# Two conditioned self-attention layers with normalisation, gating and residual output

A Trainium2 kernel in raw Bass, and a series of changes to it. Each change is traced through the code, then its result is given.

The kernel runs two attention layers over batch elements taken in pairs, the first over 8 heads of width 64 and the second over 16 heads of width 32. Each layer is one block of engine programs: SP moves data, PE multiplies and transposes, the vector engine normalises and reduces, ACT evaluates functions and evacuates PSUM, and Pool computes inverse roots and low parts. The operands of the projections are kept as high and low float32r parts, so one projection takes three matmuls for each 128-row chunk. Input rows sit in a ring of three slots, and eight PSUM banks are shared out by fixed numbers such as `QK_BANKS`. Order between engines within a block comes from counting semaphores, where `seq(per, pair, k)` gives the value that a wait needs in a given pair.

## The inputs

The reference program's inputs, by name, type and shape:

~~~text
x: float32 [64, 128, 512]
cond_2048: float32 [64, 1024]
mask_BxSx1_fk1: float32 [64, 128, 1]
mask_BxS_ff1: float32 [64, 128]
L0_cond_ln_w: float32 [512]
L0_cond_ln_b: float32 [512]
L0_cond_Wq: float32 [512, 512]
L0_cond_bq: float32 [512]
L0_cond_Wk: float32 [512, 512]
L0_cond_bk: float32 [512]
L0_cond_Wv: float32 [512, 512]
L0_cond_bv: float32 [512]
L0_cond_W_emb: float32 [1024, 1024]
L0_cond_b_emb: float32 [1024]
L0_cond_ln2_w: float32 [512]
L0_cond_ln2_b: float32 [512]
L0_cond_W_out: float32 [512, 512]
L0_cond_b_out: float32 [512]
L1_cond_norm_w: float32 [512]
L1_cond_norm_b: float32 [512]
L1_cond_q_w: float32 [512, 512]
L1_cond_q_b: float32 [512]
L1_cond_k_w: float32 [512, 512]
L1_cond_k_b: float32 [512]
L1_cond_v_w: float32 [512, 512]
L1_cond_v_b: float32 [512]
L1_cond_emb_w: float32 [1024, 1024]
L1_cond_emb_b: float32 [1024]
L1_cond_sb_norm_w: float32 [512]
L1_cond_sb_norm_b: float32 [512]
L1_cond_out_w: float32 [512, 512]
L1_cond_out_b: float32 [512]
~~~

## The kernel

This version passes the check below. Parts that the changes do not touch are left out, as marked.

~~~python
from contextlib import ExitStack
import concourse.bass as bass
from concourse import mybir
F32 = mybir.dt.float32
F32R = mybir.dt.float32r
ALU = mybir.AluOpType
ACT = mybir.ActivationFunctionType
AX_X = mybir.AxisListType.X
P = 128
PAIR = 2
RING = 3
RB = 64
BIG = -1000000.0
EPS = 1e-5
ROW_MASK = 96
ROW_SHIFT = 98
K_SCORE = 98
K_SHIFTED = 99
def seq(per, pair, k):
    return pair * per + k
def f32(ap):
    return ap.bitcast(F32)
def build(nc, T, out):
    x_d, cond_d = T["x"], T["cond_2048"]
    B, S, D = x_d.shape
    TE = cond_d.shape[1]
    NP = B // PAIR
    C = D // P
    H0, H1 = 8, 16
    HC = H1 // C
    D0, D1 = D // H0, D // H1
    KE = TE // P
    assert S == P and D1 == 32 and D0 == 64 and NP > 4
    x1_d = nc.dram_tensor("x_between_layers", [B, S, D], F32).ap()
    mask_d = nc.dram_tensor("mask_parts", [2, B, S], F32).ap()
    root = ExitStack()
    with root:
        def sem(name):
            return root.enter_context(nc.semaphore(name))
        def sb(ctx, name, shape, dt=F32):
            return ctx.enter_context(nc.sbuf_tensor(name, shape, dt))
        ps = [root.enter_context(nc.psum_tensor(f"bank{i}", [P, 512], F32)) for i in range(8)]
# ... lines 43 to 64 left out
        def vcol(name, c):
            r = vec_rows[name][0] + c
            return vec[:, r:r + 1]
# ... lines 68 to 86 left out
def setup_common(nc, T, sem, sb, ps, ident, ones, half_gain, half_shift, vec, vec_rows, n_vec, vcol,
                 mask_col, mask_hi, mask_lo, mask_d, eps, neg_half, B, D, C, KE):
    with ExitStack() as ctx:
# ... lines 90 to 118 left out
        def _(sp):
            for dst, src in loads:
                sp.dma_start(dst, src).then_inc(small_in, 16)
            for n, name in enumerate(("L0_cond_W_emb", "L1_cond_emb_w")):
                sp.dma_start(w_emb[n][:], T[name].rearrange("(k p) n -> p k n", p=P)).then_inc(emb_in[n], 16)
# ... lines 124 to 128 left out
        def _(pool):
            nc.gpsimd.memset(ident[:], 0.0).then_inc(zeroed, 1)
            pool.wait_ge(zeroed, 1)
            nc.gpsimd.affine_select(out=ident[:], in_=ident[:], compare_op=ALU.not_equal, fill=1.0, base=0,
                                    pattern=[[-1, P]], channel_multiplier=1).then_inc(ident_ready, 1)
            nc.gpsimd.memset(eps[:], EPS)
            nc.gpsimd.memset(neg_half[:], -0.5)
            nc.gpsimd.memset(f32(ones[:]), 1.0).then_inc(consts_ready, 1)
        @block.scalar
        def _(act):
            act.wait_ge(small_in, 16 * len(loads))
            nc.scalar.activation(cond_tanh[:], cond[:], ACT.Tanh, scale=0.5).then_inc(tanh_ready, 1)
            act.wait_ge(vec_ps, 1)
            nc.scalar.activation(vec[:, 0:n_vec], ps[0][:, 0:n_vec], ACT.Copy).then_inc(vec_ready, 1)
            act.wait_ge(mask_ps, 1)
            nc.scalar.activation(mask_col[:], ps[1][:, 0:2 * B].rearrange("p (l b) -> p l b", l=2), ACT.Copy)
            act.wait_ge(cond_ps, 1)
            nc.scalar.activation(cond_T[:], ps[2][:, 0:KE * B].rearrange("p (k b) -> p k b", k=KE),
                                 ACT.Copy).then_inc(cond_ready, 1)
# ... lines 148 to 190 left out
        def _(pe):
# ... lines 192 to 203 left out
            for n in range(2):
# ... lines 205 to 209 left out
                last.then_inc(emb_ps, 1)
def setup_weights(nc, layer, mats, lnw, lnb, T, sem, sb, ps, w_hi, w_lo, bias_rows, vec, vec_rows, vcol, D, C,
                  key_bias=None, qk_bias=None):
    with ExitStack() as ctx:
# ... lines 214 to 226 left out
        def _(sp):
            for n, (w, b) in enumerate(mats):
                sp.dma_start(bias_in[:, n, :], T[b].rearrange("(o d) -> o d", o=1)).then_inc(bias_loaded, 16)
            for n, (w, b) in enumerate(mats):
                sp.dma_start(raw[n][:], T[w].rearrange("(c p) n -> p c n", p=P)).then_inc(raw_in[n], 16)
        @block.gpsimd
        def _(pool):
            nc.gpsimd.memset(f32(bias_rows[:]), 0.0).then_inc(cleared, 1)
            if key_bias is not None:
                nc.gpsimd.memset(f32(key_bias[:]), 0.0).then_inc(cleared, 1)
                pool.wait_ge(cleared, 2)
                nc.gpsimd.memset(f32(key_bias[64:65, :]), 1.0)
                nc.gpsimd.memset(f32(key_bias[96:97, :]), 1.0).then_inc(cleared, 1)
# ... lines 240 to 253 left out
        @block.scalar
        def _(act):
            for n in range(4):
                act.wait_ge(folded, n + 1)
                nc.scalar.activation(w_hi[:, n], raw[n][:], ACT.Copy).then_inc(split, 1)
        @block.vector
        def _(dve):
# ... lines 261 to 263 left out
            for n in range(4):
# ... lines 265 to 269 left out
                else:
# ... lines 271 to 278 left out
                    done += 1
                    dve.wait_ge(bias_step, done)
                    nc.vector.tensor_copy(hi, bias_f[:, n, :]).then_inc(bias_step, 1)
                    done += 1
                    dve.wait_ge(bias_step, done)
                    nc.vector.tensor_tensor(lo, bias_f[:, n, :], f32(hi), ALU.subtract)
                for c in range(C):
# ... lines 286 to 292 left out
                nc.vector.tensor_tensor(w_lo[:, n], raw[n][:], f32(w_hi[:, n]), ALU.subtract)
def project_rows(nc, w_hi, w_lo, m, a_hi, a_lo, b, bank, C, ones, bias):
    yield nc.tensor.matmul(bank[:, :], ones[:], bias, start=True, stop=False)
    for c in range(C):
        yield nc.tensor.matmul(bank[:, :], a_hi[:, c, b, :], w_hi[:, m, c, :], start=False, stop=False)
        yield nc.tensor.matmul(bank[:, :], a_lo[:, c, b, :], w_hi[:, m, c, :], start=False, stop=False)
        yield nc.tensor.matmul(bank[:, :], a_hi[:, c, b, :], w_lo[:, m, c, :], start=False, stop=(c == C - 1))
def project_features(nc, w_hi, w_lo, m, f, a_hi, a_lo, dst, C, first):
    fs = slice(f * P, (f + 1) * P)
    for c in range(C):
        nc.tensor.matmul(dst, w_hi[:, m, c, fs], a_hi[:, c], start=(first and c == 0), stop=False)
        nc.tensor.matmul(dst, w_hi[:, m, c, fs], a_lo[:, c], start=False, stop=False)
        last = nc.tensor.matmul(dst, w_lo[:, m, c, fs], a_hi[:, c], start=False, stop=(c == C - 1))
    return last
def run(steps):
    last = None
    for last in steps:
        pass
    return last
def bodies(eng, NP, body):
    body(0, True, True, False)
    with eng.Fori(1, NP - 2) as i:
        body(i, False, True, False)
    body(NP - 2, False, False, False)
    body(NP - 1, False, False, True)
def layer0(nc, ctx, sem, sb, ps, x_d, x1_d, w_hi, w_lo, ident, ones, bias_rows, key_bias, mask_rows,
           half_gain, half_shift, mask_col, mask_hi, mask_lo, eps, neg_half, B, NP, D, C, H, DH):
    Q, K, V, O = range(4)
    BQ, BV, BO = range(3)
    HB = 2
    DV = P + 1
    DY = P + HB
# ... lines 325 to 340 left out
    th = sb(ctx, "th", [P, PAIR, C, P])
    hs = sb(ctx, "hs", [P, PAIR, C, P])
    h_hi = sb(ctx, "h_hi", [P, C, PAIR, P], F32R)
    h_lo = sb(ctx, "h_lo", [P, C, PAIR, P], F32R)
    x1 = sb(ctx, "x1", [P, PAIR, D])
    stats = sb(ctx, "stats", [P, PAIR, 6])
    stats_y = sb(ctx, "stats_y", [P, PAIR, 6])
    mv = sb(ctx, "mv", [P, PAIR, 2])
    mv_y = sb(ctx, "mv_y", [P, PAIR, 2])
    ve = sb(ctx, "ve", [P, PAIR])
    ve_y = sb(ctx, "ve_y", [P, PAIR])
    rstd = sb(ctx, "rstd", [P, PAIR])
    rstd_y = sb(ctx, "rstd_y", [P, PAIR])
    gains = sb(ctx, "gains", [P, 2, C, PAIR])
    mask_now = sb(ctx, "mask_now", [P, PAIR])
    seen = sb(ctx, "seen", [P, 1])
    s = {n: sem("l0_" + n) for n in (
        "preset", "rows_preset", "rows_in", "masks", "x_in", "stats", "var", "var_eps", "rstd", "xn", "xT_ps", "xT_hi", "xT_lo",
        "kT_ps", "k_neg", "k_exp", "q_ps", "q_max", "q_less", "q_exp", "v_ps", "v", "q_tr", "k_tr", "qT", "k_rows",
        "att_ps", "k_sum", "att", "y_ps", "q_sum", "y", "y_stats", "y_var", "y_var_eps", "y_rstd", "z", "z_ps", "gains",
        "g", "tanh", "silu", "h_hi", "h_lo", "o_ps", "x1", "stored")}
    block = ctx.enter_context(nc.Block())
    @block.sync
    def _(sp):
        sp.wait_ge(s["rows_preset"], 1)
        for r, part in ((64, mask_hi), (96, mask_lo)):
            sp.dma_start(f32(mask_rows[r:r + 1, :]).rearrange("o (b t) -> o b t", t=P), f32(part[:, 0, :]))\
                .then_inc(s["rows_in"], 16)
        def load(pair, slot):
            sp.dma_start(xr[:, slot], x_d[bass.ds(pair * PAIR, PAIR)].rearrange("b t d -> t b d")).then_inc(s["x_in"], 16)
        load(0, 0)
        load(1, 1)
        def store(prev):
            for b in range(PAIR):
                sp.wait_ge(s["x1"], seq(PAIR, prev, b + 1))
                sp.dma_start(x1_d[prev * PAIR + b], x1[:, b]).then_inc(s["stored"], 16)
            sp.wait_ge(s["stored"], seq(16 * PAIR, prev, 16 * PAIR))
        def body(i, first, more, last):
            if not first:
                store(i - 1)
            if more:
                sp.wait_ge(s["x_in"], seq(16, i, 32))
                load(i + 2, (i + 2) % RING)
# ... lines 384 to 386 left out
    def _(pool):
        nc.gpsimd.memset(f32(mask_rows[:]), 1.0).then_inc(s["rows_preset"], 1)
        def inverse_root(n, var, e, to, var_eps_sem, rstd_sem, pair):
            nc.gpsimd.tensor_tensor(e[:], var[:, :, 1], eps[:], ALU.add).then_inc(var_eps_sem, 1)
            pool.wait_ge(var_eps_sem, seq(1, pair, 1))
            nc.gpsimd.tensor_tensor(to[:], e[:], neg_half[:], ALU.pow).then_inc(rstd_sem, 1)
        def end(prev):
            pool.wait_ge(s["y_var"], seq(1, prev, 1))
            inverse_root(0, mv_y, ve_y, rstd_y, s["y_var_eps"], s["y_rstd"], prev)
            nc.gpsimd.tensor_copy(gains[:, 0], half_gain[:, 0, :, bass.ds(prev * PAIR, PAIR)])
            nc.gpsimd.tensor_copy(gains[:, 1], half_shift[:, 0, :, bass.ds(prev * PAIR, PAIR)]).then_inc(s["gains"], 1)
        def norm(pair):
            pool.wait_ge(s["var"], seq(1, pair, 1))
            inverse_root(1, mv, ve, rstd, s["var_eps"], s["rstd"], pair)
        def low_parts(prev):
            for b in range(PAIR):
                pool.wait_ge(s["h_hi"], seq(PAIR, prev, b + 1))
                nc.gpsimd.tensor_tensor(h_lo[:, :, b, :], hs[:, b], f32(h_hi[:, :, b, :]),
                                        ALU.subtract).then_inc(s["h_lo"], 1)
        norm(0)
        def body(i, first, more, last):
            if not first:
                end(i - 1)
            if not last:
                norm(i + 1)
            if not first:
                low_parts(i - 1)
        bodies(pool, NP, body)
        end(NP - 1)
        low_parts(NP - 1)
    @block.vector
    def _(dve):
        nc.vector.memset(v[:], 1.0)
        nc.vector.memset(att[:], 0.0).then_inc(s["preset"], 1)
        dve.wait_ge(s["preset"], 1)
        nc.vector.memset(att[0:64, :, :, P:P + 1], 1.0)
        nc.vector.memset(att[64:128, :, :, P + 1:P + 2], 1.0).then_inc(s["preset"], 1)
        def row_stats(pair, slot):
            dve.wait_ge(s["x_in"], seq(16, pair, 16) if not isinstance(pair, int) or pair > 0 else 32)
            for b in range(PAIR):
                nc.vector.bn_stats(stats[:, b], xr[:, slot, b]).then_inc(s["stats"], 1)
            dve.wait_ge(s["stats"], seq(PAIR, pair, PAIR))
            nc.vector.tensor_copy(seen[:], eps[:, 0:1])
            for b in range(PAIR):
                last = nc.vector.bn_aggr(mv[:, b], stats[:, b])
            last.then_inc(s["var"], 1)
        def norm(pair, slot):
            dve.wait_ge(s["rstd"], seq(1, pair, 1))
            for b in range(PAIR):
                nc.vector.tensor_scalar(xn[:, b], xr[:, slot, b], mv[:, b, 0:1], rstd[:, b:b + 1], ALU.subtract,
                                        ALU.mult).then_inc(s["xn"], 1)
        def x_low(pair, banks):
            for b in range(PAIR):
                dve.wait_ge(s["xT_hi"], seq(PAIR, pair, b + 1))
                nc.vector.tensor_tensor(xT_lo[:, :, b, :], banks[b][:, :].rearrange("p (c t) -> p c t", c=C),
                                        f32(xT_hi[:, :, b, :]), ALU.subtract).then_inc(s["xT_lo"], 1)
        def end_norm(prev):
            dve.wait_ge(s["y_rstd"], seq(1, prev, 1))
            for b in range(PAIR):
                nc.vector.tensor_scalar(z[:, b], z[:, b], mv_y[:, b, 0:1], rstd_y[:, b:b + 1], ALU.subtract,
                                        ALU.mult).then_inc(s["z"], 1)
# ... lines 448 to 459 left out
        def end_add(prev, slot):
            if isinstance(prev, int) and prev > 0:
                dve.wait_ge(s["stored"], seq(16 * PAIR, prev - 1, 16 * PAIR))
            for b in range(PAIR):
                dve.wait_ge(s["o_ps"], seq(PAIR, prev, b + 1))
                nc.vector.tensor_tensor(x1[:, b], ps[b][:, :], xr[:, slot, b], ALU.add).then_inc(s["x1"], 1)
        def key_maxima(i):
            for j in range(2):
                dve.wait_ge(s["kT_ps"], seq(2, i, j + 1))
                nc.vector.tensor_reduce(k_neg[:, 2 * j:2 * j + 2, :],
                                        ps[j][:, :].rearrange("p (c b t) -> p c b t", c=2, b=PAIR), AX_X, ALU.max,
                                        negate=True).then_inc(s["k_neg"], 1)
        def query_shift(i, b):
            q3 = ps[2 + b][:, :].rearrange("p (h d) -> p h d", h=H)
            dve.wait_ge(s["q_ps"], seq(PAIR, i, b + 1))
            nc.vector.reduce_max(q_max[:, b], q3, AX_X).then_inc(s["q_max"], 1)
            dve.wait_ge(s["q_max"], seq(PAIR, i, b + 1))
            nc.vector.tensor_tensor(q_exp[:, b].rearrange("p (h d) -> p h d", h=H), q3,
                                    q_max[:, b].unsqueeze(2).broadcast_to([P, H, DH]),
                                    ALU.subtract).then_inc(s["q_less"], 1)
        def attend(i):
            for b in range(PAIR):
                dve.wait_ge(s["k_tr"], seq(PAIR, i, b + 1))
                nc.vector.tensor_copy(k_rows[:, b], ps[(7, 5)[b]][:, :].rearrange("p (c t) -> p c t", c=C))\
                    .then_inc(s["k_rows"], 1)
# ... lines 485 to 501 left out
        def outputs(i):
# ... lines 503 to 507 left out
                    last = nc.vector.reciprocal(q_sum[:, b, 4 * j:4 * j + 4].rearrange("p (c r) -> p c r", c=2),
                                                a[:, :, P:P + 2])
                last.then_inc(s["q_sum"], 1)
                dve.wait_ge(s["q_sum"], seq(PAIR, i, b + 1))
                for j in range(2):
                    a = ps[banks[j]][:, 0:2 * DY].rearrange("p (c d) -> p c d", c=2)
                    for c in range(2):
                        last = nc.vector.tensor_tensor(
                            z[:, b, (2 * j + c) * P:(2 * j + c + 1) * P].rearrange("p (r d) -> p r d", r=2),
                            a[:, c, 0:P].rearrange("p (r d) -> p r d", r=2),
                            q_sum[:, b, 4 * j + 2 * c:4 * j + 2 * c + 2].unsqueeze(2).broadcast_to([P, 2, DH]),
                            ALU.mult)
                last.then_inc(s["y"], 1)
                dve.wait_ge(s["y"], seq(PAIR, i, b + 1))
                nc.vector.bn_stats(stats_y[:, b], z[:, b]).then_inc(s["y_stats"], 1)
            dve.wait_ge(s["y_stats"], seq(PAIR, i, PAIR))
            nc.vector.tensor_copy(seen[:], eps[:, 0:1])
            for b in range(PAIR):
                last = nc.vector.bn_aggr(mv_y[:, b], stats_y[:, b])
            last.then_inc(s["y_var"], 1)
        row_stats(0, 0)
        norm(0, 0)
        x_low(0, (ps[2], ps[3]))
        def body(i, first, more, last):
            if not first:
                end_norm(i - 1)
            key_maxima(i)
            if not last:
                row_stats(i + 1, (i + 1) % RING)
            query_shift(i, 0)
            query_shift(i, 1)
            if not first:
# ... lines 540 to 553 left out
    @block.scalar
    def _(act):
        def x_high(pair, banks):
            for b in range(PAIR):
                act.wait_ge(s["xT_ps"], seq(PAIR, pair, b + 1))
                nc.scalar.activation(xT_hi[:, :, b, :], banks[b][:, :].rearrange("p (c t) -> p c t", c=C),
                                     ACT.Copy).then_inc(s["xT_hi"], 1)
        def key_exps(i):
            for j in range(2):
                act.wait_ge(s["k_neg"], seq(2, i, j + 1))
                for c in (2 * j, 2 * j + 1):
                    for b in range(PAIR):
# ... lines 566 to 569 left out
        def query_exps(i):
            for b in range(PAIR):
                act.wait_ge(s["q_less"], seq(PAIR, i, b + 1))
                nc.scalar.activation(q_exp[:, b], q_exp[:, b], ACT.Exp).then_inc(s["q_exp"], 1)
        def tanhs(prev):
            for b in range(PAIR):
                act.wait_ge(s["g"], seq(PAIR, prev, b + 1))
                nc.scalar.activation(th[:, b], g[:, b], ACT.Tanh).then_inc(s["tanh"], 1)
        def h_high(prev):
            for b in range(PAIR):
                act.wait_ge(s["silu"], seq(PAIR, prev, b + 1))
                nc.scalar.activation(h_hi[:, :, b, :], hs[:, b], ACT.Copy).then_inc(s["h_hi"], 1)
        def values(i, b):
            act.wait_ge(s["v_ps"], seq(PAIR, i, b + 1))
            nc.scalar.activation(v[:, b, :, 0:P], ps[4 + b][:, :].rearrange("p (c d) -> p c d", c=C), ACT.Copy,
                                 scale=mask_now[:, b:b + 1]).then_inc(s["v"], 1)
        def query_T(i):
            for b in range(PAIR):
                act.wait_ge(s["q_tr"], seq(PAIR, i, b + 1))
                nc.scalar.activation(qT[:, b], ps[(6, 4)[b]][:, :].rearrange("p (c t) -> p c t", c=C),
                                     ACT.Copy).then_inc(s["qT"], 1)
        act.wait_ge(s["preset"], 2)
        x_high(0, (ps[2], ps[3]))
        def body(i, first, more, last):
# ... lines 594 to 597 left out
            if not first:
                tanhs(i - 1)
            act.wait_ge(s["masks"], seq(1, i, 1))
            values(i, 0)
            if not first:
# ... lines 603 to 611 left out
    def _(pe):
        pe.wait_ge(s["preset"], 2)
        pe.wait_ge(s["rows_in"], 32)
        def x_transposed(pair):
            for b in range(PAIR):
                pe.wait_ge(s["xn"], seq(PAIR, pair, b + 1))
                for c in range(C):
                    last = nc.tensor.transpose(ps[2 + b][:, c * P:(c + 1) * P], xn[:, b, c * P:(c + 1) * P], ident[:])
                last.then_inc(s["xT_ps"], 1)
        def z_transposed(prev):
            for b in range(PAIR):
                pe.wait_ge(s["z"], seq(PAIR, prev, b + 1))
                for c in range(C):
                    last = nc.tensor.transpose(ps[6 + b][:, c * P:(c + 1) * P], z[:, b, c * P:(c + 1) * P], ident[:])
                last.then_inc(s["z_ps"], 1)
        def out_rows(prev):
            for b in range(PAIR):
                pe.wait_ge(s["h_lo"], seq(PAIR, prev, b + 1))
                run(project_rows(nc, w_hi, w_lo, O, h_hi, h_lo, b, ps[b], C, ones,
                                 bias_rows[:, BO, :])).then_inc(s["o_ps"], 1)
        x_transposed(0)
        def body(i, first, more, last):
            pe.wait_ge(s["xT_lo"], seq(PAIR, i, PAIR))
            for f in range(C):
                dst = ps[f // 2][:, (f % 2) * PAIR * P:(f % 2 + 1) * PAIR * P]
# ... lines 637 to 639 left out
                if f % 2:
                    done.then_inc(s["kT_ps"], 1)
            if not first:
                pe.wait_ge(s["y"], seq(PAIR, i - 1, PAIR))
# ... lines 644 to 654 left out
            for b in range(PAIR):
                pe.wait_ge(s["q_exp"], seq(PAIR, i, b + 1))
                pe.wait_ge(s["v"], seq(PAIR, i, b + 1 if b == 0 else PAIR))
                for c in range(C):
                    done = nc.tensor.transpose(ps[(6, 4)[b]][:, c * P:(c + 1) * P], q_exp[:, b, c * P:(c + 1) * P],
                                               ident[:])
                done.then_inc(s["q_tr"], 1)
                for c in range(C):
                    done = nc.tensor.transpose(ps[(7, 5)[b]][:, c * P:(c + 1) * P], k_exp[:, c, b, :], ident[:])
                done.then_inc(s["k_tr"], 1)
            if not last:
                x_transposed(i + 1)
            for b in range(PAIR):
# ... lines 668 to 672 left out
                for c in range(C):
                    done = nc.tensor.matmul(ps[banks[c // 2]][:, (c % 2) * DV:(c % 2 + 1) * DV], k_rows[:, b, c, :],
                                            v[:, b, c, :], start=True, stop=True)
                done.then_inc(s["att_ps"], 1)
            if not last:
                pe.wait_ge(s["xT_lo"], seq(PAIR, i + 1, PAIR))
            for b in range(PAIR):
                banks = ((4, 5), (2, 3))[b]
                pe.wait_ge(s["att"], seq(PAIR, i, b + 1))
                for c in range(C):
                    done = nc.tensor.matmul(ps[banks[c // 2]][:, (c % 2) * DY:(c % 2 + 1) * DY], qT[:, b, c, :],
                                            att[:, b, c, :], start=True, stop=True)
                done.then_inc(s["y_ps"], 1)
        bodies(pe, NP, body)
        z_transposed(NP - 1)
        out_rows(NP - 1)
def layer1(nc, ctx, sem, sb, ps, x1_d, out, w_hi, w_lo, ident, ones, bias_rows, qk_bias,
           half_gain, half_shift, mask_col, mask_d, eps, neg_half, B, NP, D, C, HC, H, DH):
    Q, K, V, O = range(4)
    BV, BO = 1, 2
    DV = DH + 1
    HB = 512 // P
    HY = H // 2
# ... lines 696 to 710 left out
    th = sb(ctx, "th1", [P, PAIR, C, P])
    hs = sb(ctx, "hs1", [P, PAIR, C, P])
    h_hi = sb(ctx, "h_hi1", [P, C, PAIR, P], F32R)
    h_lo = sb(ctx, "h_lo1", [P, C, PAIR, P], F32R)
    y_out = sb(ctx, "y_out", [P, PAIR, D])
    stats = sb(ctx, "stats1", [P, PAIR, 6])
    stats_y = sb(ctx, "stats_y1", [P, PAIR, 6])
    mv = sb(ctx, "mv1", [P, PAIR, 2])
    mv_y = sb(ctx, "mv_y1", [P, PAIR, 2])
    ve = sb(ctx, "ve1", [P, PAIR])
    ve_y = sb(ctx, "ve_y1", [P, PAIR])
    rstd = sb(ctx, "rstd1", [P, PAIR])
    rstd_y = sb(ctx, "rstd_y1", [P, PAIR])
    gains = sb(ctx, "gains1", [P, 2, C, PAIR])
    mask_now = sb(ctx, "mask_now1", [P, PAIR])
    seen = sb(ctx, "seen1", [P, 1])
    s = {n: sem("l1_" + n) for n in (
        "preset", "x_in", "stats", "var", "var_eps", "rstd", "xn", "xT_ps", "xT_hi", "xT_lo", "masks",
        "qk_ps", "qk_hi", "qk_lo", "stack0", "stack1", "v_ps", "v", "s_ps", "top", "top_ps", "top_T",
        "shift0", "shift1", "w_ps", "prob", "y_ps", "p_sum", "y", "y_stats", "y_var", "y_var_eps", "y_rstd", "z",
        "z_ps", "gains", "g", "tanh", "silu", "h_hi", "h_lo", "o_ps", "out", "stored")}
    STACK_DMAS = HC * 3 * 2 + 2
    QK_BANKS = ((2, 3), (0, 1))
    V_BANKS = (0, 6)
    W_BANKS = ((4, 5, 6, 7), (1, 2, 3, 0))
    S_BANKS = (4, 5, 6, 7)
    X_BANKS = (2, 0)
    O_BANKS = (1, 3)
    Z_BANK, T_BANK = 3, 2
    block = ctx.enter_context(nc.Block())
    @block.sync
    def _(sp):
        sp.wait_ge(s["preset"], 2)
        def load(pair, slot):
            sp.dma_start(xr[:, slot], x1_d[bass.ds(pair * PAIR, PAIR)].rearrange("b t d -> t b d")).then_inc(s["x_in"], 16)
        load(0, 0)
        load(1, 1)
        def stack(i, b, first):
            if not first:
                sp.wait_ge(s["w_ps"], seq(PAIR * C, i - 1, C * (b + 1)))
            done = s[f"stack{b}"]
            for n in range(2):
                sp.dma_start(f32(k_stack[b][ROW_MASK + n:ROW_MASK + n + 1, :, :]),
                             mask_d[n, bass.ds(i * PAIR + b, 1)].unsqueeze(1).broadcast_to([1, H, P]))\
                    .then_inc(done, 16)
            sp.wait_ge(s["qk_lo"], seq(2 * C, i, 2 * C))
            for n, dst in ((0, q_stack[b]), (1, k_stack[b])):
                for a in range(HC):
                    rows = slice(DH * a, DH * a + DH)
                    for r in range(3):
                        part = qk_lo if r == (1, 2)[n] else qk_hi
                        sp.dma_start(f32(dst[DH * r:DH * r + DH, a:H:HC, :]),
                                     f32(part[rows, n, :, b, :])).then_inc(done, 16)
        def shift(i, b):
            sp.wait_ge(s["top_T"], seq(PAIR, i, b + 1))
            sp.dma_start(f32(q_stack[b][ROW_SHIFT:ROW_SHIFT + 1, :, :]),
                         f32(top_T[:, b, :])).then_inc(s[f"shift{b}"], 16)
        def store(prev, b):
            sp.wait_ge(s["out"], seq(PAIR, prev, b + 1))
            sp.dma_start(out[prev * PAIR + b], y_out[:, b]).then_inc(s["stored"], 16)
# ... lines 771 to 789 left out
    def _(pool):
        for b in range(PAIR):
            nc.gpsimd.memset(f32(q_stack[b][ROW_MASK:ROW_MASK + 3]), 1.0)
            last = nc.gpsimd.memset(f32(k_stack[b][ROW_MASK:ROW_MASK + 3]), 1.0)
        last.then_inc(s["preset"], 1)
        def end_rstd(prev, b):
            pool.wait_ge(s["y_var"], seq(PAIR, prev, b + 1))
            nc.gpsimd.tensor_tensor(ve_y[:, b:b + 1], mv_y[:, b, 1:2], eps[:, 0:1], ALU.add).then_inc(s["y_var_eps"], 1)
            pool.wait_ge(s["y_var_eps"], seq(PAIR, prev, b + 1))
            nc.gpsimd.tensor_tensor(rstd_y[:, b:b + 1], ve_y[:, b:b + 1], neg_half[:, 0:1],
                                    ALU.pow).then_inc(s["y_rstd"], 1)
        def end_gains(prev):
            nc.gpsimd.tensor_copy(gains[:, 0], half_gain[:, 1, :, bass.ds(prev * PAIR, PAIR)])
            nc.gpsimd.tensor_copy(gains[:, 1], half_shift[:, 1, :, bass.ds(prev * PAIR, PAIR)]).then_inc(s["gains"], 1)
        def norm(pair):
            pool.wait_ge(s["var"], seq(1, pair, 1))
            nc.gpsimd.tensor_tensor(ve[:], mv[:, :, 1], eps[:], ALU.add).then_inc(s["var_eps"], 1)
            pool.wait_ge(s["var_eps"], seq(1, pair, 1))
            nc.gpsimd.tensor_tensor(rstd[:], ve[:], neg_half[:], ALU.pow).then_inc(s["rstd"], 1)
        def low_part(prev, b):
            pool.wait_ge(s["h_hi"], seq(PAIR, prev, b + 1))
            nc.gpsimd.tensor_tensor(h_lo[:, :, b, :], hs[:, b], f32(h_hi[:, :, b, :]), ALU.subtract).then_inc(s["h_lo"], 1)
# ... lines 812 to 819 left out
                low_part(i - 1, 0)
                low_part(i - 1, 1)
        bodies(pool, NP, body)
        end_rstd(NP - 1, 0)
        end_gains(NP - 1)
        end_rstd(NP - 1, 1)
        low_part(NP - 1, 0)
        low_part(NP - 1, 1)
    @block.vector
    def _(dve):
        nc.vector.memset(v[:], 1.0).then_inc(s["preset"], 1)
        def row_stats(pair, slot):
            dve.wait_ge(s["x_in"], seq(16, pair, 16) if not isinstance(pair, int) or pair > 0 else 32)
            for b in range(PAIR):
                nc.vector.bn_stats(stats[:, b], xr[:, slot, b]).then_inc(s["stats"], 1)
            dve.wait_ge(s["stats"], seq(PAIR, pair, PAIR))
            nc.vector.tensor_copy(seen[:], eps[:, 0:1])
            for b in range(PAIR):
                last = nc.vector.bn_aggr(mv[:, b], stats[:, b])
            last.then_inc(s["var"], 1)
        def norm(pair, slot):
            dve.wait_ge(s["rstd"], seq(1, pair, 1))
            for b in range(PAIR):
                nc.vector.tensor_scalar(xn[:, b], xr[:, slot, b], mv[:, b, 0:1], rstd[:, b:b + 1], ALU.subtract,
                                        ALU.mult).then_inc(s["xn"], 1)
        def x_low(pair, b):
            dve.wait_ge(s["xT_hi"], seq(PAIR, pair, b + 1))
            nc.vector.tensor_tensor(xT_lo[:, :, b, :], ps[X_BANKS[b]][:, :].rearrange("p (c t) -> p c t", c=C),
                                    f32(xT_hi[:, :, b, :]), ALU.subtract).then_inc(s["xT_lo"], 1)
        def qk_low(i, n):
            for c in range(C):
                if c % 2 == 0:
                    dve.wait_ge(s["qk_hi"], seq(2 * C, i, (1 - n) * C + c + 2))
                at = (c % 2) * PAIR * P
                nc.vector.scalar_tensor_tensor(
                    qk_lo[:, n, c].rearrange("p b t -> p (b t)"), ps[QK_BANKS[n][c // 2]][:, at:at + PAIR * P],
                    qk_bias[:, n, c:c + 1], f32(qk_hi[:, n, c]).rearrange("p b t -> p (b t)"), ALU.add,
                    ALU.subtract).then_inc(s["qk_lo"], 1)
        def maxima(i, b):
            for j in range(C):
                dve.wait_ge(s["s_ps"], seq(PAIR * C, i, b * C + j + 1))
                nc.vector.tensor_reduce(top[:, b, HB * j:HB * j + HB],
                                        ps[S_BANKS[j]][:, :].rearrange("p (h t) -> p h t", h=HB), AX_X, ALU.max,
                                        negate=True).then_inc(s["top"], 1)
        def end_outputs(prev, b):
            banks = W_BANKS[b]
            dve.wait_ge(s["y_ps"], seq(PAIR, prev, b + 1))
            for j in range(2):
                a = ps[banks[j]][:, 0:HY * DV].rearrange("p (h d) -> p h d", h=HY)
                last = nc.vector.reciprocal(p_sum[:, b, HY * j:HY * j + HY], a[:, :, DH])
            last.then_inc(s["p_sum"], 1)
            dve.wait_ge(s["p_sum"], seq(PAIR, prev, b + 1))
            for j in range(2):
                a = ps[banks[j]][:, 0:HY * DV].rearrange("p (h d) -> p h d", h=HY)
                last = nc.vector.tensor_tensor(
                    z[:, b, HY * DH * j:HY * DH * (j + 1)].rearrange("p (h d) -> p h d", h=HY), a[:, :, 0:DH],
                    p_sum[:, b, HY * j:HY * j + HY].unsqueeze(2).broadcast_to([P, HY, DH]), ALU.mult)
            last.then_inc(s["y"], 1)
            dve.wait_ge(s["y"], seq(PAIR, prev, b + 1))
            nc.vector.bn_stats(stats_y[:, b], z[:, b]).then_inc(s["y_stats"], 1)
            dve.wait_ge(s["y_stats"], seq(PAIR, prev, b + 1))
            nc.vector.tensor_copy(seen[:], eps[:, 0:1])
            nc.vector.bn_aggr(mv_y[:, b], stats_y[:, b]).then_inc(s["y_var"], 1)
        def end_norm(prev, b):
            dve.wait_ge(s["y_rstd"], seq(PAIR, prev, b + 1))
            nc.vector.tensor_scalar(z[:, b], z[:, b], mv_y[:, b, 0:1], rstd_y[:, b:b + 1], ALU.subtract,
                                    ALU.mult).then_inc(s["z"], 1)
        def end_gate(prev, b):
            if b == 0:
                dve.wait_ge(s["gains"], seq(1, prev, 1))
            dve.wait_ge(s["z_ps"], seq(PAIR, prev, b + 1))
            for c in range(C):
                last = nc.vector.tensor_scalar(g[:, b, c, :], ps[Z_BANK][:, c * P:(c + 1) * P],
                                               gains[:, 0, c, b:b + 1], gains[:, 1, c, b:b + 1], ALU.mult, ALU.add)
            last.then_inc(s["g"], 1)
        def end_silu(prev, b):
            dve.wait_ge(s["tanh"], seq(PAIR, prev, b + 1))
            nc.vector.scalar_tensor_tensor(hs[:, b], th[:, b], 1.0, g[:, b], ALU.add, ALU.mult).then_inc(s["silu"], 1)
        def end_add(prev, slot, b):
            if isinstance(prev, int) and prev > 0:
                dve.wait_ge(s["stored"], seq(16 * PAIR, prev - 1, 16 * PAIR))
            dve.wait_ge(s["o_ps"], seq(PAIR, prev, b + 1))
            nc.vector.tensor_tensor(y_out[:, b], ps[O_BANKS[b]][:, :], xr[:, slot, b], ALU.add).then_inc(s["out"], 1)
# ... lines 903 to 935 left out
            end_norm(NP - 1, b)
        for b in range(PAIR):
            end_gate(NP - 1, b)
        for b in range(PAIR):
            end_silu(NP - 1, b)
        for b in range(PAIR):
            end_add(NP - 1, (NP - 1) % RING, b)
    @block.scalar
    def _(act):
        def x_high(pair, b):
            act.wait_ge(s["xT_ps"], seq(PAIR, pair, b + 1))
            nc.scalar.activation(xT_hi[:, :, b, :], ps[X_BANKS[b]][:, :].rearrange("p (c t) -> p c t", c=C),
                                 ACT.Copy).then_inc(s["xT_hi"], 1)
        def qk_high(i, n):
            for c in range(C):
                if c % 2 == 0:
                    act.wait_ge(s["qk_ps"], seq(C, i, (1 - n) * 2 + c // 2 + 1))
                at = (c % 2) * PAIR * P
                nc.scalar.activation(qk_hi[:, n, c].rearrange("p b t -> p (b t)"),
                                     ps[QK_BANKS[n][c // 2]][:, at:at + PAIR * P], ACT.Identity,
                                     bias=qk_bias[:, n, c:c + 1]).then_inc(s["qk_hi"], 1)
        def exps(prev, b):
            for j in range(C):
                act.wait_ge(s["w_ps"], seq(PAIR * C, prev, b * C + j + 1))
                nc.scalar.activation(prob[:, HB * j:HB * j + HB, :],
                                     ps[W_BANKS[b][j]][:, :].rearrange("p (h t) -> p h t", h=HB),
                                     ACT.Exp).then_inc(s["prob"], 1)
        def values(i, b):
            act.wait_ge(s["v_ps"], seq(PAIR, i, b + 1))
            nc.scalar.activation(v[:, b, :, 0:DH], ps[V_BANKS[b]][:, :].rearrange("p (h d) -> p h d", h=H), ACT.Copy,
                                 scale=mask_now[:, b:b + 1]).then_inc(s["v"], 1)
        def tanh(prev, b):
            act.wait_ge(s["g"], seq(PAIR, prev, b + 1))
            nc.scalar.activation(th[:, b], g[:, b], ACT.Tanh).then_inc(s["tanh"], 1)
        def h_high(prev, b):
            act.wait_ge(s["silu"], seq(PAIR, prev, b + 1))
            nc.scalar.activation(h_hi[:, :, b, :], hs[:, b], ACT.Copy).then_inc(s["h_hi"], 1)
        def shift_out(i, b):
            act.wait_ge(s["top_ps"], seq(PAIR, i, b + 1))
            nc.scalar.activation(top_T[:, b, :], ps[T_BANK][0:H, b * P:(b + 1) * P], ACT.Copy).then_inc(s["top_T"], 1)
        act.wait_ge(s["preset"], 2)
        x_high(0, 0)
        x_high(0, 1)
        def body(i, first, more, last):
            nc.scalar.activation(mask_now[:], mask_col[:, 1, bass.ds(i * PAIR, PAIR)], ACT.Copy).then_inc(s["masks"], 1)
            qk_high(i, 1)
            qk_high(i, 0)
            act.wait_ge(s["masks"], seq(1, i, 1))
            for b in range(PAIR):
                if not first:
# ... lines 986 to 1007 left out
    def _(pe):
        pe.wait_ge(s["preset"], 2)
        def x_transposed(pair, b):
            pe.wait_ge(s["xn"], seq(PAIR, pair, b + 1))
            for c in range(C):
                last = nc.tensor.transpose(ps[X_BANKS[b]][:, c * P:(c + 1) * P], xn[:, b, c * P:(c + 1) * P], ident[:])
            last.then_inc(s["xT_ps"], 1)
        def z_transposed(prev, b):
            pe.wait_ge(s["z"], seq(PAIR, prev, b + 1))
            if b == 1:
                pe.wait_ge(s["g"], seq(PAIR, prev, 1))
            for c in range(C):
                last = nc.tensor.transpose(ps[Z_BANK][:, c * P:(c + 1) * P], z[:, b, c * P:(c + 1) * P], ident[:])
            last.then_inc(s["z_ps"], 1)
        def out_rows(prev, b):
            pe.wait_ge(s["h_lo"], seq(PAIR, prev, b + 1))
            run(project_rows(nc, w_hi, w_lo, O, h_hi, h_lo, b, ps[O_BANKS[b]], C, ones,
                             bias_rows[:, BO, :])).then_inc(s["o_ps"], 1)
        def value_rows(i, b):
            done = None
            for done in project_rows(nc, w_hi, w_lo, V, xT_hi, xT_lo, b, ps[V_BANKS[b]], C, ones,
                                     bias_rows[:, BV, :]):
                yield done
            done.then_inc(s["v_ps"], 1)
        def weight_scores(prev, b, j):
            for a in range(HB):
                h = HB * j + a
                last = nc.tensor.matmul(ps[W_BANKS[b][j]][:, a * P:(a + 1) * P], k_stack[b][0:K_SHIFTED, h, :],
                                        q_stack[b][0:K_SHIFTED, h, :], start=True, stop=True)
            last.then_inc(s["w_ps"], 1)
        def mixed(prev, b, h):
            if h % HB == 0:
                pe.wait_ge(s["prob"], seq(PAIR * C, prev, b * C + h // HB + 1))
            j, a = h // HY, h % HY
            last = nc.tensor.matmul(ps[W_BANKS[b][j]][:, a * DV:(a + 1) * DV], prob[:, h, :], v[:, b, h, :],
                                    start=True, stop=True)
            if h == H - 1:
                last.then_inc(s["y_ps"], 1)
# ... lines 1046 to 1057 left out
        def scores(i, b):
            pe.wait_ge(s[f"stack{b}"], seq(16 * STACK_DMAS, i, 16 * STACK_DMAS))
            for j in range(C):
                for a in range(HB):
                    h = HB * j + a
                    last = nc.tensor.matmul(ps[S_BANKS[j]][:, a * P:(a + 1) * P], q_stack[b][0:K_SCORE, h, :],
                                            k_stack[b][0:K_SCORE, h, :], start=True, stop=True)
                last.then_inc(s["s_ps"], 1)
        def shift_row(i, b):
            pe.wait_ge(s["top"], seq(PAIR * C, i, C * (b + 1)))
            if b == 1:
                pe.wait_ge(s["top_T"], seq(PAIR, i, 1))
            nc.tensor.transpose(ps[T_BANK][0:H, b * P:(b + 1) * P], top[:, b, :], ident[:]).then_inc(s["top_ps"], 1)
        x_transposed(0, 0)
        x_transposed(0, 1)
        def body(i, first, more, last):
            pe.wait_ge(s["xT_lo"], seq(PAIR, i, PAIR))
            for n in (1, 0):
                for f in range(C):
                    if n == 0 and f == 0 and not first:
                        pe.wait_ge(s["top_T"], seq(PAIR, i - 1, PAIR))
                    if n == 0 and f == 2:
                        pe.wait_ge(s["qk_lo"], seq(2 * C, i, 1))
                    dst = ps[QK_BANKS[n][f // 2]][:, (f % 2) * PAIR * P:(f % 2 + 1) * PAIR * P]
                    done = project_features(nc, w_hi, w_lo, n, f, xT_hi, xT_lo, dst, C, True)
                    if f % 2:
                        done.then_inc(s["qk_ps"], 1)
            for b in range(PAIR):
                pe.wait_ge(s["qk_lo"], seq(2 * C, i, (2, 2 * C)[b]))
                steps = value_rows(i, b)
                if not first:
                    attention(i - 1, b, steps)
                run(steps)
            if not first:
                z_transposed(i - 1, 0)
            pe.wait_ge(s["v"], seq(PAIR, i, PAIR))
            scores(i, 0)
            if not first:
                z_transposed(i - 1, 1)
            if not last:
                x_transposed(i + 1, 0)
            if not first:
# ... lines 1100 to 1102 left out
            if not last:
                x_transposed(i + 1, 1)
                pe.wait_ge(s["xT_lo"], seq(PAIR, i + 1, 1))
            shift_row(i, 0)
            if not first:
# ... lines 1108 to 1118 left out
_INS = ["x", "cond_2048", "mask_BxSx1_fk1", "mask_BxS_ff1", "L0_cond_ln_w", "L0_cond_ln_b", "L0_cond_Wq",
# ... lines 1120 to 1124 left out
def kernel(**inputs):
# ... lines 1126 to 1131 left out
    for name in _INS:
        a = _np.ascontiguousarray(inputs[name])
        arrays[f"in_{name}"] = a
        tensors[name] = nc.dram_tensor(f"in_{name}", a.shape, _mybir.dt.from_np(a.dtype), kind="ExternalInput").ap()
    out = nc.dram_tensor("out", inputs["x"].shape, _mybir.dt.float32, kind="ExternalOutput").ap()
# ... lines 1137 to 1140 left out
~~~

## The check

Each version is built for the chip and then run in the instruction-level simulator with its race detector on. The run must end, and the outputs must be finite and agree with the reference within bounds. A version can fail by a data race (a PSUM bank conflict among them), a semaphore race, a deadlock, NaN or inf, wrong values, a read of memory that it has not written, or a refusal by the build. The simulator fills memory that was never written with NaN and refuses most reads of bytes that still belong to an earlier tile.

## Change 1, to the kernel above

~~~diff
--- before.py
+++ after.py
@@ -353,7 +353,6 @@
     rstd_y = sb(ctx, "rstd_y", [P, PAIR])
     gains = sb(ctx, "gains", [P, 2, C, PAIR])
     mask_now = sb(ctx, "mask_now", [P, PAIR])
-    seen = sb(ctx, "seen", [P, 1])
     s = {n: sem("l0_" + n) for n in (
         "preset", "rows_preset", "rows_in", "masks", "x_in", "stats", "var", "var_eps", "rstd", "xn", "xT_ps", "xT_hi", "xT_lo",
         "kT_ps", "k_neg", "k_exp", "q_ps", "q_max", "q_less", "q_exp", "v_ps", "v", "q_tr", "k_tr", "qT", "k_rows",
@@ -425,8 +424,8 @@
             dve.wait_ge(s["x_in"], seq(16, pair, 16) if not isinstance(pair, int) or pair > 0 else 32)
             for b in range(PAIR):
                 nc.vector.bn_stats(stats[:, b], xr[:, slot, b]).then_inc(s["stats"], 1)
+            dve.wait_ge(s["preset"], 1)
             dve.wait_ge(s["stats"], seq(PAIR, pair, PAIR))
-            nc.vector.tensor_copy(seen[:], eps[:, 0:1])
             for b in range(PAIR):
                 last = nc.vector.bn_aggr(mv[:, b], stats[:, b])
             last.then_inc(s["var"], 1)
@@ -520,8 +519,8 @@
                 last.then_inc(s["y"], 1)
                 dve.wait_ge(s["y"], seq(PAIR, i, b + 1))
                 nc.vector.bn_stats(stats_y[:, b], z[:, b]).then_inc(s["y_stats"], 1)
+            dve.wait_ge(s["preset"], 1)
             dve.wait_ge(s["y_stats"], seq(PAIR, i, PAIR))
-            nc.vector.tensor_copy(seen[:], eps[:, 0:1])
             for b in range(PAIR):
                 last = nc.vector.bn_aggr(mv_y[:, b], stats_y[:, b])
             last.then_inc(s["y_var"], 1)
@@ -723,7 +722,6 @@
     rstd_y = sb(ctx, "rstd_y1", [P, PAIR])
     gains = sb(ctx, "gains1", [P, 2, C, PAIR])
     mask_now = sb(ctx, "mask_now1", [P, PAIR])
-    seen = sb(ctx, "seen1", [P, 1])
     s = {n: sem("l1_" + n) for n in (
         "preset", "x_in", "stats", "var", "var_eps", "rstd", "xn", "xT_ps", "xT_hi", "xT_lo", "masks",
         "qk_ps", "qk_hi", "qk_lo", "stack0", "stack1", "v_ps", "v", "s_ps", "top", "top_ps", "top_T",
@@ -832,8 +830,8 @@
             dve.wait_ge(s["x_in"], seq(16, pair, 16) if not isinstance(pair, int) or pair > 0 else 32)
             for b in range(PAIR):
                 nc.vector.bn_stats(stats[:, b], xr[:, slot, b]).then_inc(s["stats"], 1)
+            dve.wait_ge(s["preset"], 1)
             dve.wait_ge(s["stats"], seq(PAIR, pair, PAIR))
-            nc.vector.tensor_copy(seen[:], eps[:, 0:1])
             for b in range(PAIR):
                 last = nc.vector.bn_aggr(mv[:, b], stats[:, b])
             last.then_inc(s["var"], 1)
@@ -848,8 +846,7 @@
                                     f32(xT_hi[:, :, b, :]), ALU.subtract).then_inc(s["xT_lo"], 1)
         def qk_low(i, n):
             for c in range(C):
-                if c % 2 == 0:
-                    dve.wait_ge(s["qk_hi"], seq(2 * C, i, (1 - n) * C + c + 2))
+                dve.wait_ge(s["qk_hi"], seq(2 * C, i, (1 - n) * C + c + 1))
                 at = (c % 2) * PAIR * P
                 nc.vector.scalar_tensor_tensor(
                     qk_lo[:, n, c].rearrange("p b t -> p (b t)"), ps[QK_BANKS[n][c // 2]][:, at:at + PAIR * P],
@@ -877,8 +874,8 @@
             last.then_inc(s["y"], 1)
             dve.wait_ge(s["y"], seq(PAIR, prev, b + 1))
             nc.vector.bn_stats(stats_y[:, b], z[:, b]).then_inc(s["y_stats"], 1)
+            dve.wait_ge(s["preset"], 1)
             dve.wait_ge(s["y_stats"], seq(PAIR, prev, b + 1))
-            nc.vector.tensor_copy(seen[:], eps[:, 0:1])
             nc.vector.bn_aggr(mv_y[:, b], stats_y[:, b]).then_inc(s["y_var"], 1)
         def end_norm(prev, b):
             dve.wait_ge(s["y_rstd"], seq(PAIR, prev, b + 1))
@@ -948,8 +945,7 @@
                                  ACT.Copy).then_inc(s["xT_hi"], 1)
         def qk_high(i, n):
             for c in range(C):
-                if c % 2 == 0:
-                    act.wait_ge(s["qk_ps"], seq(C, i, (1 - n) * 2 + c // 2 + 1))
+                act.wait_ge(s["qk_ps"], seq(2 * C, i, (1 - n) * C + c + 1))
                 at = (c % 2) * PAIR * P
                 nc.scalar.activation(qk_hi[:, n, c].rearrange("p b t -> p (b t)"),
                                      ps[QK_BANKS[n][c // 2]][:, at:at + PAIR * P], ACT.Identity,
@@ -1079,9 +1075,7 @@
                     if n == 0 and f == 2:
                         pe.wait_ge(s["qk_lo"], seq(2 * C, i, 1))
                     dst = ps[QK_BANKS[n][f // 2]][:, (f % 2) * PAIR * P:(f % 2 + 1) * PAIR * P]
-                    done = project_features(nc, w_hi, w_lo, n, f, xT_hi, xT_lo, dst, C, True)
-                    if f % 2:
-                        done.then_inc(s["qk_ps"], 1)
+                    project_features(nc, w_hi, w_lo, n, f, xT_hi, xT_lo, dst, C, True).then_inc(s["qk_ps"], 1)
             for b in range(PAIR):
                 pe.wait_ge(s["qk_lo"], seq(2 * C, i, (2, 2 * C)[b]))
                 steps = value_rows(i, b)
~~~

The change replaces the copies into `seen` in both layers with waits on `preset`, and makes `qk_ps` count, and `qk_high` and `qk_low` wait on, single features instead of bank halves in pairs. Two things are to be checked: whether each `bn_aggr` still reads `stats` or `stats_y` only after they are written, and whether PE, `qk_high` and `qk_low` never access one `QK_BANKS` bank at once.

`row_stats` raises `stats` once per `bn_stats` and waits for 2·pair + 2, so both writes of the pair are in that count. `outputs` does so with `y_stats`, and `end_outputs` waits for 2·prev + b + 1, which includes its own `bn_stats`. A memset early in each vector block raises `preset`, so the new waits pass. Each `bn_aggr` reads finished data.

D is 8·64 = 512, so C is 4. `QK_BANKS[1]` is `(0, 1)`, and `f // 2` puts features 0 and 1 of n = 1 in bank 0. After feature 0, PE raises `qk_ps` to 1 and goes on, with no wait, to feature 1's 12 matmuls into columns 256 to 511. `qk_high(0, 1)` waits at c = 0 for 1, so ACT reads bank 0 while PE writes it. The Trainium skill's "PSUM — Partial Sum Buffer" counts that as a collision even on disjoint columns.

`qk_low` holds a second fault: at `qk_hi` 1 it reads bank 0 beside ACT's c = 1. That count comes only from the activation that has already collided with PE, so the PE clash is met first.

Verdict: it fails with a data race.

Result: the version failed with a data race.

~~~text
PsumBankConflict: PSUM bank conflict (core 0): Activation READ(bank0) and the earlier PE WRITE(bank0) both use PSUM bank 0, partitions 0-31, and nothing orders them: the earlier instruction is PE instruction #5915 and engine Activation is only synchronized with PE instructions through #5903. Two engines may not access one 2048-byte PSUM bank within the same 32-partition quadrant at the same time, reads included and whether or not their bytes overlap (here partitions 0-127 on PE and 0-127 on Activation): the bank is one single-ported RAM per partition and the hardware does not arbitrate. On trn2 the NEFF runs to completion and NRT reports TRAINIUM_NC_ERROR_TYPE_PSUM_COLLISION (NRT_EXEC_COMPLETED_WITH_ERR, code 1004), a colliding read can return corrupted data and a colliding Activation or DVE write is mostly dropped; measured for every pairing of a PE write, an Activation read or write and a DVE read or write in one block, clean across quadrants and across banks. Order the two with a semaphore wait, or put them on different banks. (neuron-cc's scheduler fences such pairs, in a pass concourse does not run; Tile serializes the accesses to each PSUM bank.)
[cut]
~~~

## Change 2, to the kernel above

~~~diff
--- before.py
+++ after.py
@@ -426,7 +426,7 @@
             for b in range(PAIR):
                 nc.vector.bn_stats(stats[:, b], xr[:, slot, b]).then_inc(s["stats"], 1)
             dve.wait_ge(s["stats"], seq(PAIR, pair, PAIR))
-            nc.vector.tensor_copy(seen[:], eps[:, 0:1])
+            dve.wait_ge(s["preset"], 1)
             for b in range(PAIR):
                 last = nc.vector.bn_aggr(mv[:, b], stats[:, b])
             last.then_inc(s["var"], 1)
@@ -521,7 +521,7 @@
                 dve.wait_ge(s["y"], seq(PAIR, i, b + 1))
                 nc.vector.bn_stats(stats_y[:, b], z[:, b]).then_inc(s["y_stats"], 1)
             dve.wait_ge(s["y_stats"], seq(PAIR, i, PAIR))
-            nc.vector.tensor_copy(seen[:], eps[:, 0:1])
+            dve.wait_ge(s["preset"], 1)
             for b in range(PAIR):
                 last = nc.vector.bn_aggr(mv_y[:, b], stats_y[:, b])
             last.then_inc(s["y_var"], 1)
~~~

In `layer0`, the copy from `eps` into `seen` that stands before `bn_aggr` in `row_stats` and `outputs` gives way to a wait on `preset`. Two things are to be checked: whether `bn_aggr` reads `stats` and `stats_y` only after every `bn_stats` write has landed, and whether `preset` has always reached 1 when the vector engine meets the new wait.

In `row_stats` each of the two `bn_stats` raises `stats` by 1, and an increment attached to an engine instruction fires when that instruction completes. Through pair p the total is 2p + 2, and `dve.wait_ge(s["stats"], seq(PAIR, pair, PAIR))`, which stays in place, asks for exactly 2p + 2. In `outputs` each b raises `y_stats` once, and the wait after the loop asks for 2i + 2. Neither wait can pass with one write missing, so `bn_aggr` finds both halves written. The removed copy moved `eps` into `seen`, which `bn_aggr` does not read.

The vector block itself issues `nc.vector.memset(att[:], 0.0).then_inc(s["preset"], 1)`, and its next line is `dve.wait_ge(s["preset"], 1)`. Both stand before `row_stats(0, 0)`, so the engine has already seen the value 1 when it meets the first new wait. A later memset raises `preset` to 2, which also satisfies a wait for at least 1. The new waits ask for the constant 1 in every trip and need nothing from another engine, so they neither block nor remove an order.

Verdict: it passes the check.

Result: the version passed the check.

## Change 3, on top of change 2

This one passes the check and is taken as given; a later change starts from it.

~~~diff
--- before.py
+++ after.py
@@ -426,7 +426,6 @@
             for b in range(PAIR):
                 nc.vector.bn_stats(stats[:, b], xr[:, slot, b]).then_inc(s["stats"], 1)
             dve.wait_ge(s["stats"], seq(PAIR, pair, PAIR))
-            dve.wait_ge(s["preset"], 1)
             for b in range(PAIR):
                 last = nc.vector.bn_aggr(mv[:, b], stats[:, b])
             last.then_inc(s["var"], 1)
@@ -521,7 +520,6 @@
                 dve.wait_ge(s["y"], seq(PAIR, i, b + 1))
                 nc.vector.bn_stats(stats_y[:, b], z[:, b]).then_inc(s["y_stats"], 1)
             dve.wait_ge(s["y_stats"], seq(PAIR, i, PAIR))
-            dve.wait_ge(s["preset"], 1)
             for b in range(PAIR):
                 last = nc.vector.bn_aggr(mv_y[:, b], stats_y[:, b])
             last.then_inc(s["y_var"], 1)
~~~

## Change 4, on top of change 2

~~~diff
--- before.py
+++ after.py
@@ -426,7 +426,7 @@
             for b in range(PAIR):
                 nc.vector.bn_stats(stats[:, b], xr[:, slot, b]).then_inc(s["stats"], 1)
             dve.wait_ge(s["stats"], seq(PAIR, pair, PAIR))
-            dve.wait_ge(s["preset"], 1)
+            nc.vector.tensor_copy(seen[:], eps[:, 0:1])
             for b in range(PAIR):
                 last = nc.vector.bn_aggr(mv[:, b], stats[:, b])
             last.then_inc(s["var"], 1)
@@ -521,7 +521,7 @@
                 dve.wait_ge(s["y"], seq(PAIR, i, b + 1))
                 nc.vector.bn_stats(stats_y[:, b], z[:, b]).then_inc(s["y_stats"], 1)
             dve.wait_ge(s["y_stats"], seq(PAIR, i, PAIR))
-            dve.wait_ge(s["preset"], 1)
+            nc.vector.tensor_copy(seen[:], eps[:, 0:1])
             for b in range(PAIR):
                 last = nc.vector.bn_aggr(mv_y[:, b], stats_y[:, b])
             last.then_inc(s["y_var"], 1)
@@ -878,7 +878,7 @@
             dve.wait_ge(s["y"], seq(PAIR, prev, b + 1))
             nc.vector.bn_stats(stats_y[:, b], z[:, b]).then_inc(s["y_stats"], 1)
             dve.wait_ge(s["y_stats"], seq(PAIR, prev, b + 1))
-            nc.vector.tensor_copy(seen[:], eps[:, 0:1])
+            dve.wait_ge(s["preset"], 1)
             nc.vector.bn_aggr(mv_y[:, b], stats_y[:, b]).then_inc(s["y_var"], 1)
         def end_norm(prev, b):
             dve.wait_ge(s["y_rstd"], seq(PAIR, prev, b + 1))
~~~

The change restores the copy into `seen` at both places in `layer0`, and in `end_outputs` of `layer1` replaces that copy with a wait on `preset`. Two things are to be checked: whether `preset` in `layer1` reaches 1 without needing the vector engine to pass the new wait, and whether `bn_aggr` reads `stats_y[:, b]` only after its `bn_stats` has completed.

In `layer1`, `preset` has two printed increments: Pool's `last.then_inc(s["preset"], 1)` after its four memsets, and `nc.vector.memset(v[:], 1.0).then_inc(s["preset"], 1)`, the first instruction of the vector block. Pool waits for nothing before its memsets, and the vector memset stands ahead of every call of `end_outputs`. PE begins with `pe.wait_ge(s["preset"], 2)`, and `end_outputs` begins by waiting for `y_ps`, which PE raises in `mixed`. When the vector engine meets the new wait, `preset` has therefore already been 2, and a wait for 1 passes at once. No circle can form.

`end_outputs` raises `y_stats` once per call, on the completion of `nc.vector.bn_stats(stats_y[:, b], z[:, b])`. The next line waits for `seq(PAIR, prev, b + 1)`, which is 2·prev + b + 1. Earlier calls bring 2·prev + b increments, so the last one needed is this call's own. `bn_aggr` reads the same `stats_y[:, b]` behind that wait. In `layer0` the restored copies only write `seen` from `eps`, and the `stats` and `y_stats` waits remain above them.

Verdict: it passes the check.

Result: the version passed the check.

## Change 5, on top of change 3

~~~diff
--- before.py
+++ after.py
@@ -426,6 +426,7 @@
             for b in range(PAIR):
                 nc.vector.bn_stats(stats[:, b], xr[:, slot, b]).then_inc(s["stats"], 1)
             dve.wait_ge(s["stats"], seq(PAIR, pair, PAIR))
+            nc.vector.tensor_copy(seen[:], eps[:, 0:1])
             for b in range(PAIR):
                 last = nc.vector.bn_aggr(mv[:, b], stats[:, b])
             last.then_inc(s["var"], 1)
@@ -520,6 +521,7 @@
                 dve.wait_ge(s["y"], seq(PAIR, i, b + 1))
                 nc.vector.bn_stats(stats_y[:, b], z[:, b]).then_inc(s["y_stats"], 1)
             dve.wait_ge(s["y_stats"], seq(PAIR, i, PAIR))
+            nc.vector.tensor_copy(seen[:], eps[:, 0:1])
             for b in range(PAIR):
                 last = nc.vector.bn_aggr(mv_y[:, b], stats_y[:, b])
             last.then_inc(s["y_var"], 1)
@@ -831,7 +833,6 @@
             for b in range(PAIR):
                 nc.vector.bn_stats(stats[:, b], xr[:, slot, b]).then_inc(s["stats"], 1)
             dve.wait_ge(s["stats"], seq(PAIR, pair, PAIR))
-            nc.vector.tensor_copy(seen[:], eps[:, 0:1])
             for b in range(PAIR):
                 last = nc.vector.bn_aggr(mv[:, b], stats[:, b])
             last.then_inc(s["var"], 1)
@@ -846,8 +847,7 @@
                                     f32(xT_hi[:, :, b, :]), ALU.subtract).then_inc(s["xT_lo"], 1)
         def qk_low(i, n):
             for c in range(C):
-                if c % 2 == 0:
-                    dve.wait_ge(s["qk_hi"], seq(2 * C, i, (1 - n) * C + c + 2))
+                dve.wait_ge(s["qk_hi"], seq(2 * C, i, (1 - n) * C + c + 1))
                 at = (c % 2) * PAIR * P
                 nc.vector.scalar_tensor_tensor(
                     qk_lo[:, n, c].rearrange("p b t -> p (b t)"), ps[QK_BANKS[n][c // 2]][:, at:at + PAIR * P],
~~~

The change restores the copies into `seen` in `layer0`, removes the one in `row_stats` of `layer1`, and makes `qk_low` wait on `qk_hi` once per feature. Two things are to be checked: whether `qk_low` and `qk_high` never access the same `QK_BANKS` bank at the same time, and whether the `stats` wait alone orders `bn_aggr` after both `bn_stats` writes.

`QK_BANKS[1]` is `(0, 1)`, and `c // 2` sends c = 0 and c = 1 of n = 1 to bank 0, in columns 0 to 255 and 256 to 511, on all 128 partitions. `qk_high` raises `qk_hi` once per activation but waits on `qk_ps` only at even c, so its activation for c = 1 follows c = 0 without a wait.

In the first trip `qk_low(0, 1)` waits at c = 0 for (1 - 1)·4 + 0 + 1 = 1. ACT reaches 1 when c = 0 is done, and then reads bank 0 for c = 1. The vector engine, released by the same count, reads bank 0 for c = 0 in `scalar_tensor_tensor`. No wait orders the two reads. The Trainium skill's "PSUM — Partial Sum Buffer" says that two engines on one bank and quadrant collide, two reads included, and that such reads mostly return wrong data.

In `row_stats` two `bn_stats` raise `stats` per pair and the wait asks for 2·pair + 2, so `bn_aggr` follows both without the copy. The order is lost in `qk_low`, first in bank 0 and in the same way in the other `QK_BANKS` banks.

Verdict: it fails with a data race.

Result: the version failed with a data race.

~~~text
PsumBankConflict: PSUM bank conflict (core 0): DVE READ(bank0) and the earlier Activation READ(bank0) both use PSUM bank 0, partitions 0-31, and nothing orders them: the earlier instruction is Activation instruction #689 and engine DVE is only synchronized with Activation instructions through #688. Two engines may not access one 2048-byte PSUM bank within the same 32-partition quadrant at the same time, reads included and whether or not their bytes overlap (here partitions 0-127 on Activation and 0-127 on DVE): the bank is one single-ported RAM per partition and the hardware does not arbitrate. On trn2 the NEFF runs to completion and NRT reports TRAINIUM_NC_ERROR_TYPE_PSUM_COLLISION (NRT_EXEC_COMPLETED_WITH_ERR, code 1004), a colliding read can return corrupted data and a colliding Activation or DVE write is mostly dropped; measured for every pairing of a PE write, an Activation read or write and a DVE read or write in one block, clean across quadrants and across banks. Order the two with a semaphore wait, or put them on different banks. (neuron-cc's scheduler fences such pairs, in a pass concourse does not run; Tile serializes the accesses to each PSUM bank.)
[cut]
~~~
